# Rescheduling of the hidden-layer and last-tile phases of the GNN aggregation kernel, with later loads of the residual input

A Trainium2 kernel in raw Bass, reviewed for correctness before it was run.

## The reference

~~~python
import numpy as np
import jax
import jax.numpy as jnp
def _softmax(x, axis=-1):
    return jax.nn.softmax(x, axis=axis)
def _gelu(x):
    return jax.nn.gelu(x, approximate=True)
def _silu(x):
    return jax.nn.silu(x)
def _sigmoid(x):
    return jax.nn.sigmoid(x)
def _layernorm(x, axis=-1, eps=1e-05):
    m = jnp.mean(x, axis=axis, keepdims=True)
    v = jnp.var(x, axis=axis, keepdims=True)
    return (x - m) / jnp.sqrt(v + eps)
def _scatter_add(tgt, idx, src, axis=0):
    return tgt.at[idx].add(src)
def _segment_sum(src, seg, n):
    return jax.ops.segment_sum(src, seg, n)
kernel_name = 'mk_adj_preln_d1_adj_r2_ccc0b9'
def setup_inputs(seed: int=0):
    np.random.seed(seed)
    _w = jnp.asarray
    def _rec_inputs():
        import jax
        import jax.numpy as jnp
        _gk = jax.random.key(seed)
        x = -0.0002928 + 1 * jax.random.normal(jax.random.fold_in(_gk, 1), (8192, 256), jnp.float32)
        _a = jax.random.bernoulli(jax.random.fold_in(_gk, 2), 0.00195312, (8192, 8192))
        _a = jnp.logical_or(_a, jnp.eye(8192, dtype=bool))
        _af = _a.astype(jnp.float32)
        adj = _af
        return (x, adj)
    x, adj = _rec_inputs()
    def _L0_gnn_setup():
        import jax, jax.numpy as jnp
        import numpy as np
        N = 4096
        F_IN = 256
        F_OUT = 256
        DENSITY = 0.01
        key = jax.random.key(seed)
        k_x, k_adj, k_w, k_b = jax.random.split(key, 4)
        input_features = jax.random.normal(k_x, (N, F_IN), dtype=jnp.float32)
        adj = (jax.random.uniform(k_adj, (N, N)) < DENSITY).astype(jnp.float32)
        idx = jnp.arange(N)
        adj = adj.at[idx, idx].set(1.0)
        W = jax.random.normal(k_w, (F_IN, F_OUT), dtype=jnp.float32) / np.sqrt(F_IN)
        b = jax.random.normal(k_b, (F_OUT,), dtype=jnp.float32) * 0.01
        return {'input_features': input_features, 'adj': adj, 'W': W, 'b': b}
    _L0_gnn_all = _L0_gnn_setup()
    _L0_gnn_in = {k: v for k, v in _L0_gnn_all.items() if k in ('W', 'b')}
    del _L0_gnn_all
    return {'x': x, 'adj': adj, 'L0_gnn_W': _L0_gnn_in['W'], 'L0_gnn_b': _L0_gnn_in['b']}
def reference(x, adj, L0_gnn_W, L0_gnn_b):
    import jax
    import jax.numpy as jnp
    def _L0_gnn_ref(input_features, adj, W, b):
        import jax, jax.numpy as jnp
        import numpy as np
        N = 4096
        F_IN = 256
        F_OUT = 256
        DENSITY = 0.01
        A = (adj != 0).astype(input_features.dtype)
        hidden = input_features @ W + b
        deg = jnp.sum(A, axis=0)
        return A @ hidden / deg[:, None]
    h = jnp.maximum(_layernorm(x, axis=-1), 0.0)
    x = x + _L0_gnn_ref(h, adj, L0_gnn_W, L0_gnn_b)
    return x
_drawn_inputs = setup_inputs
def setup_inputs(seed=0):
    import zlib
    import numpy as np
    out = dict(_drawn_inputs(seed))
    spreads = {}
    factors = {'L0_gnn_b': 6.034}
    for name, (base, spread) in spreads.items():
        noise = np.random.default_rng([zlib.crc32(name.encode()), seed]).standard_normal(out[name].shape)
        drawn = base * np.exp(spread * noise) if base else spread * noise
        out[name] = jnp.asarray(drawn.astype(out[name].dtype))
    for name, factor in factors.items():
        out[name] = (out[name] * factor).astype(out[name].dtype)
    return out
~~~

## The kernel before

This version passed the check below.

~~~python
from contextlib import ExitStack
import numpy as np
import concourse.bass as bass
from concourse import mybir
FP32 = mybir.dt.float32
FP16 = mybir.dt.float16
FP8 = mybir.dt.float8e5
I32 = mybir.dt.int32
U32 = mybir.dt.uint32
U16 = mybir.dt.uint16
U8 = mybir.dt.uint8
ALU = mybir.AluOpType
ACT = mybir.ActivationFunctionType
AX = mybir.AxisListType
P = 128
QUADS = 4
QP = P // QUADS
MASK_INT = 4
MASK_FP8 = 2.0 ** -14
LN_EPS = 1e-5
FP16_TOP = 2.0 ** 14
def gnn_kernel(nc, x, adj, w, b, out):
    N, F = x.shape
    TILES = N // P
    QUARTER = N // QUADS
    CHUNKS = 4
    RUN = QUARTER // CHUNKS
    BLOCKS = RUN // P
    LANES = 4
    GROUPS = N // P
    CG = GROUPS // CHUNKS
    PAIRS = GROUPS // 2
    CP = PAIRS // CHUNKS
    FH = F // P
    SLOTS = 2 * CHUNKS
    BODIES = TILES // 2
    SEG = 4
    SEGS = BODIES // SEG
    assert (2 * SEG + 1) * 4 * MASK_INT < 256
    XB = 4
    BATCHES = TILES // XB
    ADJ_X = 2 * CHUNKS
    UNITS = GROUPS // LANES
    LOADS = [(0, 1), (1, 1), (2, 2), (4, 4), (8, 4), (12, 4)]
    assert LOADS[-1][0] + LOADS[-1][1] == UNITS and LANES == 4
    ctx = ExitStack()
    with ctx:
        def sb(name, shape, dt):
            return ctx.enter_context(nc.sbuf_tensor(name, shape, dt))
        def pb(name):
            return ctx.enter_context(nc.psum_tensor(name, [P, 512], FP32))
        def sem(name):
            return ctx.enter_context(nc.semaphore(name))
        h_parts = sb("h_parts", [P, GROUPS, 2 * F], FP16)
        acc = sb("acc", [P, TILES * F], FP32)
        xs = acc[:, :].rearrange("p (g f) -> p g f", f=F)
        adj_in = sb("adj_in", [P, CHUNKS, 4 * RUN], FP32)
        mask = sb("mask", [P, 2, 4 * RUN], U8)
        maskT = sb("maskT", [P, SLOTS, 4 * RUN], FP8)
        counts = sb("counts", [P, CHUNKS, RUN], U8)
        halves = sb("halves", [P, 2 * RUN], U8)
        fours = sb("fours", [P, RUN], U8)
        x_wait = sb("x_wait", [P, XB * F], FP32)
        early = sb("early", [P, 2 * XB * F], FP32)
        rel = early[:, 0:4 * F].rearrange("p (u g f) -> p u g f", u=2, g=2)
        w_sb = early[:, 4 * F:4 * F + FH * F].rearrange("p (h f) -> p h f", h=FH)
        b_all = early[:, 6 * F:7 * F]
        ident = early[:, 7 * F:7 * F + P]
        ones = early[:, 7 * F + P:7 * F + 2 * P]
        assert FH == 2 and 2 * P == F
        col_sum = sb("col_sum", [P, QUARTER], FP16)
        hs = maskT[:, SLOTS - 3:SLOTS, :].bitcast(FP32)
        low = sb("low", [P, 2, F], FP32)
        b_col = sb("b_col", [P, FH], FP32)
        w_top = sb("w_top", [P, FH], FP32)
        bound = sb("bound", [P, FH], FP32)
        pow2 = sb("pow2", [P, FH], FP32)
        scale = sb("scale", [P, FH], FP32)
        unscale_all = sb("unscale_all", [P, F], FP32)
        diag = low[:, :, :].rearrange("p i (h m) -> p i h m", h=FH)
        quad = sb("quad", [P, QUADS], FP16)
        stats = sb("stats", [P, 2 * LANES, 6], FP32)
        mv = sb("mv", [P, GROUPS, 2], FP32)
        veps = sb("veps", [P, GROUPS], FP32)
        rvar = sb("rvar", [P, GROUPS], FP32)
        root = sb("root", [P, GROUPS], FP32)
        newt = sb("newt", [P, 3, LANES], FP32)
        rstd = sb("rstd", [P, GROUPS], FP32)
        shift = sb("shift", [P, GROUPS], FP32)
        rdeg = sb("rdeg", [P, TILES], FP32)
        deg_q = sb("deg_q", [P, TILES], FP32)
        ps_x = [pb("ps_x0"), pb("ps_x1")]
        ps_h = [pb("ps_h0"), pb("ps_h1")]
        ps_y = [pb("ps_y0"), pb("ps_y1")]
        ps_m = pb("ps_m")
        s_adj = [sem(f"adj_loaded{c}") for c in range(CHUNKS)]
        s_x = [sem(f"x_loaded{n}") for n in range(len(LOADS))]
        s_w = sem("w_loaded")
        s_bias = sem("bias_loaded")
        s_const = sem("constants_made")
        s_ident = sem("ident_zeroed")
        s_wT = sem("w_transposed")
        s_scale_step = sem("scale_step")
        s_bcast = sem("scales_broadcast")
        s_ws = sem("weights_scaled")
        s_ln = sem("layernorm_step")
        s_rvar = sem("inverse_variance_ready")
        s_root = sem("root_ready")
        s_rstd = sem("rstd_ready")
        s_stats = sem("unit_statistics")
        s_xn0 = sem("first_group_normalized")
        s_xn = sem("pair_normalized")
        s_xT = sem("pair_transposed")
        s_relu = sem("pair_relu_done")
        s_hid = sem("pair_hidden_in_psum")
        s_hs = sem("pair_hidden_in_sbuf")
        s_hi = sem("pair_value_written")
        s_lo = sem("pair_remainder_written")
        s_mask = sem("mask_made")
        s_maskT = sem("mask_transposed")
        s_halves = sem("half_sums")
        s_fours = sem("sums_over_c")
        s_count = sem("counts_added")
        s_zero = sem("counts_zeroed")
        s_used = sem("maskT_used")
        s_low = sem("low_copied")
        s_acc = sem("tile_added")
        s_unscaled = sem("tile_unscaled")
        s_sums = sem("column_sums_flushed")
        s_deg = sem("degrees_in_psum")
        s_rdeg = sem("degree_step")
        s_xl = [sem(f"x_again{n}") for n in range(BATCHES)]
        s_fin = sem("batch_final")
        s_scaled4 = sem("fourth_tile_scaled")
        s_fin4 = sem("fourth_tile_final")
        s_out = sem("out_stored")
        block = ctx.enter_context(nc.Block())
        adj_v = adj.rearrange("(t c r) (q k n) -> q k r t c n", c=4, r=QP, q=QUADS, k=CHUNKS)
        x_v = x.rearrange("(q b w l) f -> q w b (l f)", q=QUADS, w=QP, l=LANES)
        xs_v = acc[:, :].rearrange("p (b n) -> p b n", n=LANES * F)
        x_rows = x.rearrange("(t p) f -> p t f", p=P)
        out_rows = out.rearrange("(t p) f -> p t f", p=P)
        def x_again(n):
            if n < ADJ_X:
                at = adj_in[:, n // 2, :][:, (n % 2) * XB * F:(n % 2 + 1) * XB * F]
            elif n < ADJ_X + 2:
                at = early[:, (n - ADJ_X) * XB * F:(n - ADJ_X + 1) * XB * F]
            elif n == ADJ_X + 2:
                at = x_wait[:, :]
            elif n == ADJ_X + 3:
                at = mask[:, :, :].bitcast(FP32).rearrange("p k n -> p (k n)")
            elif n < ADJ_X + 6:
                at = maskT[:, 2 * (n - ADJ_X - 4):2 * (n - ADJ_X - 4) + 2, :].bitcast(FP32)\
                    .rearrange("p k n -> p (k n)")
            else:
                return x_again(n - ADJ_X - 6)
            return at.rearrange("p (t f) -> p t f", f=F)
        def stationary(slot, blk, lane):
            return maskT[:, slot, :].rearrange("p (b m l) -> p b m l", b=BLOCKS, l=LANES)[:, blk, :, lane]
        @block.sync
        def _(sp):
            def load_adj(tile, chunk):
                for q in range(QUADS):
                    sp.dma_start(adj_in[QP * q:QP * q + QP, chunk, :].rearrange("r (c n) -> r c n", c=4),
                                 adj_v[q, chunk, :, bass.ds(tile, 1), :, :].rearrange("r t c n -> r (t c) n"))\
                      .then_inc(s_adj[chunk], 16)
            for n, (b0, nb) in enumerate(LOADS):
                for q in range(QUADS):
                    sp.dma_start(xs_v[QP * q:QP * q + QP, b0:b0 + nb, :],
                                 x_v[q, :, b0:b0 + nb, :]).then_inc(s_x[n], 16)
                if n >= 3:
                    load_adj(0, n - 3)
            load_adj(0, CHUNKS - 1)
            def load_tiles(first, end):
                with sp.Fori(first, end) as tile:
                    for k in range(CHUNKS):
                        sp.wait_ge(s_mask, tile * CHUNKS + (k + 1 - CHUNKS))
                        load_adj(tile, k)
            def load_x(n):
                sp.dma_start(x_again(n), x_rows[:, XB * n:XB * (n + 1), :]).then_inc(s_xl[n], 16)
            load_tiles(1, 2 * SEG)
            sp.wait_ge(s_hs, PAIRS)
            for n in range(ADJ_X, ADJ_X + 3):
                load_x(n)
            load_tiles(2 * SEG, TILES)
            for n in range(ADJ_X):
                if n % 2 == 0:
                    sp.wait_ge(s_mask, (TILES - 1) * CHUNKS + n // 2 + 1)
                load_x(n)
            sp.wait_ge(s_sums, SEGS)
            load_x(ADJ_X + 3)
            for n in range(BATCHES):
                if n in (1, 2):
                    sp.wait_ge(s_used, (TILES - 2) * CHUNKS + 2 * n)
                    load_x(ADJ_X + 3 + n)
                sp.wait_ge(s_fin, n + 1)
                if n < BATCHES - 1:
                    sp.wait_ge(s_fin4, n + 1)
                end = XB * (n + 1) if n < BATCHES - 1 else TILES - 1
                sp.dma_start(out_rows[:, XB * n:end, :], xs[:, XB * n:end, :]).then_inc(s_out, 16)
                if n + ADJ_X + 6 < BATCHES:
                    load_x(n + ADJ_X + 6)
            sp.wait_ge(s_fin, BATCHES + 1)
            sp.dma_start(out_rows[:, TILES - 1:TILES, :], xs[:, TILES - 1:TILES, :]).then_inc(s_out, 16)
            sp.wait_ge(s_out, 16 * (BATCHES + 1))
        @block.gpsimd
        def _(pool):
            nc.gpsimd.memset(ident, 0.0).then_inc(s_ident, 1)
            pool.wait_ge(s_ident, 1)
            nc.gpsimd.affine_select(out=ident, in_=ident, compare_op=ALU.not_equal, fill=1.0,
                                    base=0, pattern=[[-1, P]], channel_multiplier=1).then_inc(s_const, 1)
            nc.gpsimd.memset(ones, 1.0).then_inc(s_const, 1)
            nc.gpsimd.memset(counts[:, :, :].bitcast(U32), 0)
            nc.gpsimd.memset(col_sum[:, :], 0.0).then_inc(s_zero, 1)
            def remainder(u):
                pool.wait_ge(s_hi, u + 1)
                nc.gpsimd.tensor_tensor(h_parts[:, 2 * u:2 * u + 2, F:2 * F],
                                        hs[:, u % 3, :].rearrange("p (g f) -> p g f", g=2),
                                        h_parts[:, 2 * u:2 * u + 2, 0:F], ALU.subtract).then_inc(s_lo, 1)
            for u in range(PAIRS):
                remainder(u)
            with pool.Fori(0, TILES - 2) as tile:
                pool.wait_ge(s_acc, tile + 1)
                nc.gpsimd.tensor_tensor(acc[:, bass.ds(tile * F, F)], acc[:, bass.ds(tile * F, F)],
                                        unscale_all[:, :], ALU.mult).then_inc(s_unscaled, 1)
            for n in range(BATCHES - 1):
                tile = XB * n + XB - 1
                pool.wait_ge(s_xl[n], 16)
                pool.wait_ge(s_scaled4, n + 1)
                nc.gpsimd.tensor_tensor(xs[:, tile, :], xs[:, tile, :], x_again(n)[:, XB - 1, :],
                                        ALU.add).then_inc(s_fin4, 1)
        @block.scalar
        def _(act):
            act.dma_start(w_sb, w.rearrange("(h p) f -> p h f", p=P)).then_inc(s_w, 16)
            act.dma_start(b_all, b.rearrange("(o f) -> o f", o=1).broadcast_to([P, F]))\
               .then_inc(s_bias, 16)
            act.dma_start(b_col[:, :], b.rearrange("(h p) -> p h", p=P),
                          allow_slow_non_contiguous=True).then_inc(s_bias, 16)
            def take_root(m):
                act.wait_ge(s_rvar, m + 1)
                nc.scalar.activation(root[:, LANES * m:LANES * (m + 1)], rvar[:, LANES * m:LANES * (m + 1)],
                                     ACT.Sqrt).then_inc(s_root, 1)
            def normalize(u):
                if u % 2 == 0:
                    act.wait_ge(s_rstd, u // 2 + 1)
                for g in (2 * u, 2 * u + 1):
                    if g % LANES:
                        last = nc.scalar.activation(xs[:, g, :], xs[:, g, :], ACT.Identity,
                                                    bias=shift[:, g:g + 1], scale=rstd[:, g:g + 1])
                last.then_inc(s_xn, 1)
            def rectify(u):
                act.wait_ge(s_xT, u + 1)
                if u >= 2:
                    act.wait_ge(s_hid, u - 1)
                nc.scalar.activation(rel[:, u % 2, :, :], ps_x[u % 2][:, :].rearrange("p (g f) -> p g f", g=2),
                                     ACT.Relu).then_inc(s_relu, 1)
            def value(u):
                act.wait_ge(s_hs, u + 1)
                nc.scalar.activation(h_parts[:, 2 * u:2 * u + 2, 0:F],
                                     hs[:, u % 3, :].rearrange("p (g f) -> p g f", g=2),
                                     ACT.Copy).then_inc(s_hi, 1)
            take_root(0)
            normalize(0)
            normalize(1)
            for m in range(UNITS):
                rectify(2 * m)
                if m + 1 < UNITS:
                    take_root(m + 1)
                if m > 0:
                    value(2 * m - 1)
                rectify(2 * m + 1)
                if m + 1 < UNITS:
                    normalize(2 * m + 2)
                value(2 * m)
                if m + 1 < UNITS:
                    normalize(2 * m + 3)
            value(PAIRS - 1)
            def copy_low(tile, bank, first):
                act.wait_ge(s_used, tile * CHUNKS + CHUNKS)
                if not first:
                    act.wait_ge(s_acc, tile - 1)
                nc.scalar.activation(low[:, bank, :], ps_y[bank][:, F:2 * F], ACT.Copy).then_inc(s_low, 1)
            for bank in range(2):
                copy_low(bank, bank, True)
            with act.Fori(1, BODIES - 1) as body:
                for bank in range(2):
                    copy_low(body * 2 + bank, bank, False)
            act.wait_ge(s_rdeg, 2)
            for n in range(BATCHES - 1):
                if n == (BATCHES - 1) // 2:
                    copy_low(TILES - 2, 0, False)
                tile = XB * n + XB - 1
                act.wait_ge(s_unscaled, tile + 1)
                nc.scalar.activation(xs[:, tile, :], xs[:, tile, :], ACT.Copy,
                                     scale=rdeg[:, tile:tile + 1]).then_inc(s_scaled4, 1)
            copy_low(TILES - 1, 1, False)
        @block.vector
        def _(dve):
            nc.vector.memset(quad[:, :], 0.0).then_inc(s_scale_step, 1)
            dve.wait_ge(s_scale_step, 1)
            for q in range(QUADS):
                nc.vector.memset(quad[QP * q:QP * (q + 1), q:q + 1], 1.0)
            scale_steps = [1]
            def scale_step(ins):
                scale_steps[0] += 1
                ins.then_inc(s_scale_step, 1)
            def scale_wait():
                dve.wait_ge(s_scale_step, scale_steps[0])
            def diagonal(i, h):
                return nc.vector.tensor_scalar(diag[:, i, h, :], ident, (scale, pow2)[i][:, h:h + 1], None, ALU.mult)
            def scale_weights():
                dve.wait_ge(s_bcast, 1)
                for h in range(FH):
                    nc.vector.tensor_tensor(w_sb[:, h, :], w_sb[:, h, :], ps_m[:, 0:F], ALU.mult)
                nc.vector.tensor_tensor(b_all, b_all, ps_m[:, 0:F], ALU.mult)
                assert FP16_TOP * MASK_FP8 == 1.0
                nc.vector.tensor_copy(unscale_all[:, :], ps_m[:, F:2 * F]).then_inc(s_ws, 1)
            ln_steps = [0]
            def ln_step(ins):
                ln_steps[0] += 1
                ins.then_inc(s_ln, 1)
            def ln_wait():
                dve.wait_ge(s_ln, ln_steps[0])
            def statistics(m, i):
                if i == 0:
                    for n, (m0, _) in enumerate(LOADS):
                        if m == m0:
                            dve.wait_ge(s_x[n], 16 * QUADS)
                ins = nc.vector.bn_stats(stats[:, LANES * (m % 2) + i, :], xs[:, LANES * m + i, :])
                if i == LANES - 1:
                    ins.then_inc(s_stats, 1)
            def aggregate(m):
                dve.wait_ge(s_stats, m + 1)
                for i in range(LANES):
                    last = nc.vector.bn_aggr(mv[:, LANES * m + i, :], stats[:, LANES * (m % 2) + i, :])
                ln_step(last)
            def rows(t, m):
                return t[:, LANES * m:LANES * (m + 1)]
            def add_eps(m):
                ln_wait()
                ln_step(nc.vector.tensor_scalar(rows(veps, m), mv[:, LANES * m:LANES * (m + 1), 1], LN_EPS, None,
                                                ALU.add))
            def invert(m):
                ln_wait()
                nc.vector.reciprocal(rows(rvar, m), rows(veps, m)).then_inc(s_rvar, 1)
            def newton_square(m):
                dve.wait_ge(s_root, m + 1)
                ln_step(nc.vector.tensor_tensor(newt[:, 0, :], rows(root, m), rows(root, m), ALU.mult))
            def newton_times(m):
                ln_wait()
                ln_step(nc.vector.tensor_tensor(newt[:, 1, :], newt[:, 0, :], rows(veps, m), ALU.mult))
            def newton_factor(m):
                ln_wait()
                ln_step(nc.vector.tensor_scalar(newt[:, 2, :], newt[:, 1, :], -0.5, 1.5, ALU.mult, ALU.add))
            def newton_end(m):
                ln_wait()
                ln_step(nc.vector.tensor_tensor(rows(rstd, m), rows(root, m), newt[:, 2, :], ALU.mult))
            def shift_by(m):
                ln_wait()
                nc.vector.scalar_tensor_tensor(out=rows(shift, m), in0=mv[:, LANES * m:LANES * (m + 1), 0],
                                               scalar=-1.0, in1=rows(rstd, m),
                                               op0=ALU.mult, op1=ALU.mult).then_inc(s_rstd, 1)
            def normalize_first(m):
                g = LANES * m
                nc.vector.tensor_scalar(xs[:, g, :], xs[:, g, :], mv[:, g, 0:1], rstd[:, g:g + 1],
                                        ALU.subtract, ALU.mult).then_inc(s_xn0, 1)
            def add_bias(u):
                dve.wait_ge(s_hid, u + 1)
                if u >= 3:
                    dve.wait_ge(s_lo, u - 2)
                nc.vector.tensor_tensor(hs[:, u % 3, :].rearrange("p (g f) -> p g f", g=2),
                                        ps_h[u % 2][:, :].rearrange("p (g f) -> p g f", g=2),
                                        b_all[:, None, :].broadcast_to([P, 2, F]), ALU.add).then_inc(s_hs, 1)
            def make_mask(tile, k):
                dve.wait_ge(s_adj[k], tile * (16 * QUADS) + 16 * QUADS)
                nc.vector.tensor_scalar(mask[:, k % 2, :], adj_in[:, k, :], 0.0, float(MASK_INT),
                                        ALU.not_equal, ALU.mult).then_inc(s_mask, 1)
            def transpose_mask(tile, parity, k, refill):
                if refill:
                    dve.wait_ge(s_used, tile * CHUNKS + (k + 1 - SLOTS))
                nc.vector.transpose(
                    maskT[:, parity * CHUNKS + k, :].bitcast(U32).rearrange("p (b c r) -> p b c r", b=BLOCKS, c=4),
                    mask[:, k % 2, :].bitcast(U32).rearrange("p (c b w) -> p b c w", c=4, b=BLOCKS))\
                  .then_inc(s_maskT, 1)
            def halve(k):
                m16 = mask[:, k % 2, :].bitcast(U16)
                nc.vector.tensor_tensor(halves[:, :].bitcast(U16), m16[:, 0:RUN], m16[:, RUN:2 * RUN],
                                        ALU.add).then_inc(s_halves, 1)
            def quarter(n):
                h16 = halves[:, :].bitcast(U16)
                dve.wait_ge(s_halves, n + 1)
                nc.vector.tensor_tensor(fours[:, :].bitcast(U16), h16[:, 0:RUN // 2], h16[:, RUN // 2:RUN],
                                        ALU.add).then_inc(s_fours, 1)
            def count(n, k):
                dve.wait_ge(s_fours, n + 1)
                nc.vector.tensor_tensor(counts[:, k, :].bitcast(U16), counts[:, k, :].bitcast(U16),
                                        fours[:, :].bitcast(U16), ALU.add).then_inc(s_count, 1)
            def do_chunk(tile, parity, k, refill, count_before=True):
                make_mask(tile, k)
                if count_before:
                    count(tile * CHUNKS + (k - 1), (k - 1) % CHUNKS)
                dve.wait_ge(s_mask, tile * CHUNKS + (k + 1))
                halve(k)
                transpose_mask(tile, parity, k, refill)
                quarter(tile * CHUNKS + k)
            def add_low(tile, bank):
                dve.wait_ge(s_low, tile + 1)
                nc.vector.tensor_tensor(acc[:, bass.ds(tile * F, F)], ps_y[bank][:, 0:F], low[:, bank, :],
                                        ALU.add).then_inc(s_acc, 1)
            def flush(seg, last):
                dve.wait_ge(s_count, seg * (2 * SEG * CHUNKS) + (2 * SEG * CHUNKS - 1 + last))
                wide = col_sum[:, :].rearrange("p (k n) -> p k n", k=CHUNKS)
                nc.vector.tensor_tensor(wide, wide, counts[:, :, :], ALU.add).then_inc(s_sums, 1)
                if not last:
                    dve.wait_ge(s_sums, seg + 1)
                    nc.vector.memset(counts[:, :, :].bitcast(U32), 0).then_inc(s_zero, 1)
                    dve.wait_ge(s_zero, seg + 2)
            def body_steps(body):
                for parity in range(2):
                    for k in range(CHUNKS):
                        do_chunk(body * 2 + parity, parity, k, True)
                    add_low(body * 2 + (parity - 2), parity)
            dve.wait_ge(s_bias, 32)
            scale_step(nc.vector.scalar_tensor_tensor(out=bound[:, :], in0=b_col[:, :], scalar=-1.0,
                                                      in1=b_col[:, :], op0=ALU.mult, op1=ALU.max))
            dve.wait_ge(s_wT, 1)
            scale_step(nc.vector.tensor_reduce(w_top[:, :], ps_x[0][:, :].rearrange("p (h k) -> p h k", h=FH),
                                               AX.X, ALU.max, apply_absolute_value=True))
            statistics(0, 0)
            scale_wait()
            scale_step(nc.vector.scalar_tensor_tensor(out=bound[:, :], in0=w_top[:, :], scalar=float(F),
                                                      in1=bound[:, :], op0=ALU.mult, op1=ALU.add))
            statistics(0, 1)
            scale_wait()
            scale_step(nc.vector.tensor_scalar(bound[:, :], bound[:, :], 2.0 ** -100, None, ALU.max))
            statistics(0, 2)
            scale_wait()
            scale_step(nc.vector.tensor_scalar(pow2[:, :].bitcast(I32), bound[:, :].bitcast(I32), 0x7F800000, None,
                                               ALU.bitwise_and))
            statistics(0, 3)
            scale_wait()
            scale_step(nc.vector.reciprocal(scale[:, :], pow2[:, :]))
            aggregate(0)
            scale_wait()
            scale_step(nc.vector.tensor_scalar(scale[:, :], scale[:, :], FP16_TOP, None, ALU.mult))
            add_eps(0)
            dve.wait_ge(s_const, 1)
            diagonal(1, 0)
            invert(0)
            diagonal(1, 1)
            scale_wait()
            diagonal(0, 0)
            newton_square(0)
            scale_step(diagonal(0, 1))
            newton_times(0)
            newton_factor(0)
            newton_end(0)
            shift_by(0)
            normalize_first(0)
            scale_weights()
            for i in range(LANES):
                statistics(1, i)
            for m in range(UNITS):
                ahead, after = m + 1 < UNITS, m + 2 < UNITS
                if ahead:
                    aggregate(m + 1)
                if after:
                    statistics(m + 2, 0)
                if ahead:
                    add_eps(m + 1)
                if after:
                    statistics(m + 2, 1)
                if ahead:
                    invert(m + 1)
                if m == 0:
                    dve.wait_ge(s_zero, 1)
                else:
                    add_bias(2 * m - 1)
                if ahead:
                    newton_square(m + 1)
                if after:
                    statistics(m + 2, 2)
                if ahead:
                    newton_times(m + 1)
                if after:
                    statistics(m + 2, 3)
                if ahead:
                    newton_factor(m + 1)
                    newton_end(m + 1)
                    shift_by(m + 1)
                    normalize_first(m + 1)
                add_bias(2 * m)
                chunk, part = m // BLOCKS, m % BLOCKS
                if chunk > 0 and part == 1:
                    make_mask(0, chunk - 1)
                    if chunk > 1:
                        count(chunk - 2, chunk - 2)
                elif chunk > 0 and part == 2:
                    halve(chunk - 1)
                    transpose_mask(0, 0, chunk - 1, False)
                elif chunk > 0 and part == 3:
                    quarter(chunk - 1)
                    if m == UNITS - 1:
                        do_chunk(0, 0, CHUNKS - 1, False)
            do_chunk(1, 1, 0, False)
            add_bias(PAIRS - 1)
            dve.wait_ge(s_lo, PAIRS)
            for k in range(1, CHUNKS):
                do_chunk(1, 1, k, False)
            with dve.Fori(1, SEG) as body:
                body_steps(body)
            flush(0, False)
            with dve.Fori(1, SEGS - 1) as seg:
                with dve.Fori(0, SEG) as r:
                    body_steps(seg * SEG + r)
                flush(seg, False)
            with dve.Fori((SEGS - 1) * SEG, BODIES) as body:
                body_steps(body)
            count(TILES * CHUNKS - 1, CHUNKS - 1)
            flush(SEGS - 1, True)
            dve.wait_ge(s_deg, 1)
            nc.vector.tensor_scalar(deg_q[:, :].rearrange("p (q b) -> p b q", q=QUADS),
                                    ps_m[:, 0:TILES].rearrange("p (b q) -> p b q", q=QUADS),
                                    1.0 / MASK_INT, None, ALU.mult).then_inc(s_rdeg, 1)
            dve.wait_ge(s_rdeg, 1)
            nc.vector.reciprocal(rdeg[:, :], deg_q[:, :]).then_inc(s_rdeg, 1)
            dve.wait_ge(s_rdeg, 2)
            def finish(tile):
                return nc.vector.scalar_tensor_tensor(
                    out=xs[:, tile, :], in0=xs[:, tile, :], scalar=rdeg[:, tile:tile + 1],
                    in1=x_again(tile // XB)[:, tile % XB, :], op0=ALU.mult, op1=ALU.add)
            def unscale(tile):
                dve.wait_ge(s_acc, tile + 1)
                nc.vector.tensor_tensor(xs[:, tile, :], xs[:, tile, :], unscale_all[:, :], ALU.mult)\
                  .then_inc(s_unscaled, 1)
            for n in range(BATCHES - 1):
                dve.wait_ge(s_xl[n], 16)
                dve.wait_ge(s_unscaled, XB * (n + 1) - 1)
                for t in range(XB - 1):
                    last = finish(XB * n + t)
                last.then_inc(s_fin, 1)
            dve.wait_ge(s_unscaled, TILES - 2)
            add_low(TILES - 2, 0)
            unscale(TILES - 2)
            dve.wait_ge(s_xl[BATCHES - 1], 16)
            finish(TILES - 4)
            finish(TILES - 3)
            dve.wait_ge(s_unscaled, TILES - 1)
            finish(TILES - 2).then_inc(s_fin, 1)
            add_low(TILES - 1, 1)
            unscale(TILES - 1)
            dve.wait_ge(s_unscaled, TILES)
            finish(TILES - 1).then_inc(s_fin, 1)
        @block.tensor
        def _(pe):
            pe.wait_ge(s_const, 1)
            pe.wait_ge(s_w, 16)
            for fh in range(FH):
                for kh in range(FH):
                    last = nc.tensor.transpose(ps_x[0][:, (fh * FH + kh) * P:(fh * FH + kh + 1) * P],
                                               w_sb[:, kh, fh * P:(fh + 1) * P], ident)
            last.then_inc(s_wT, 1)
            pe.wait_ge(s_const, 2)
            pe.wait_ge(s_scale_step, 9)
            for i in range(2):
                for h in range(FH):
                    last = nc.tensor.matmul(ps_m[:, (i * FH + h) * P:(i * FH + h + 1) * P], ones,
                                            diag[:, i, h, :], start=True, stop=True)
            last.then_inc(s_bcast, 1)
            def transpose_pair(u):
                pe.wait_ge(s_xn0, u // 2 + 1)
                pe.wait_ge(s_xn, u + 1)
                if u >= 2:
                    pe.wait_ge(s_relu, u - 1)
                for g in range(2):
                    for h in range(FH):
                        last = nc.tensor.transpose(ps_x[u % 2][:, (g * FH + h) * P:(g * FH + h + 1) * P],
                                                   xs[:, 2 * u + g, h * P:(h + 1) * P], ident)
                last.then_inc(s_xT, 1)
            def multiply_pair(u):
                pe.wait_ge(s_relu, u + 1)
                if u == 0:
                    pe.wait_ge(s_ws, 1)
                if u >= 2:
                    pe.wait_ge(s_hs, u - 1)
                for g in range(2):
                    for h in range(FH):
                        last = nc.tensor.matmul(ps_h[u % 2][:, g * F:(g + 1) * F],
                                                rel[:, u % 2, g, h * P:(h + 1) * P], w_sb[:, h, :],
                                                start=(h == 0), stop=(h == FH - 1))
                last.then_inc(s_hid, 1)
            def hidden(k):
                for u in range(k * CP, (k + 1) * CP):
                    transpose_pair(u)
                    if u > k * CP:
                        multiply_pair(u - 1)
                multiply_pair((k + 1) * CP - 1)
            def multiply_chunk(tile, parity, k, reuse):
                pe.wait_ge(s_maskT, tile * CHUNKS + (k + 1))
                if k == 0 and reuse:
                    pe.wait_ge(s_acc, tile - 1)
                nc.tensor.nop(nofuse=True)
                for blk in range(BLOCKS):
                    for lane in range(LANES):
                        g = (k * BLOCKS + blk) * LANES + lane
                        last = nc.tensor.matmul(ps_y[parity][:, :], stationary(parity * CHUNKS + k, blk, lane),
                                                h_parts[:, g, :], start=(g == 0), stop=(g == GROUPS - 1))
                last.then_inc(s_used, 1)
            hidden(0)
            for k in range(1, CHUNKS):
                hidden(k)
                pe.wait_ge(s_lo, k * CP)
                multiply_chunk(0, 0, k - 1, False)
            pe.wait_ge(s_lo, PAIRS)
            multiply_chunk(0, 0, CHUNKS - 1, False)
            for k in range(CHUNKS):
                multiply_chunk(1, 1, k, False)
            with pe.Fori(1, BODIES - 1) as body:
                for parity in range(2):
                    for k in range(CHUNKS):
                        multiply_chunk(body * 2 + parity, parity, k, True)
            for k in range(CHUNKS):
                if k == CHUNKS - 2:
                    pe.wait_ge(s_sums, SEGS)
                    for blk in range(QUARTER // P):
                        last = nc.tensor.matmul(ps_m[:, QUADS * blk:QUADS * (blk + 1)],
                                                col_sum[:, blk * P:(blk + 1) * P], quad[:, :],
                                                start=True, stop=True)
                    last.then_inc(s_deg, 1)
                multiply_chunk(TILES - 2, 0, k, True)
            for k in range(CHUNKS):
                multiply_chunk(TILES - 1, 1, k, True)
_INS = ["x", "adj", "L0_gnn_W", "L0_gnn_b"]
def kernel(**inputs):
    import concourse.bacc as bacc
    from concourse.bass_utils import run_bass_kernel_spmd
    nc = bacc.Bacc("TRN2", target_bir_lowering=False, num_devices=1)
    arrays, args = {}, []
    for name in _INS:
        a = np.ascontiguousarray(inputs[name])
        arrays[f"in_{name}_dram"] = a
        args.append(nc.dram_tensor(f"in_{name}_dram", a.shape, mybir.dt.from_np(a.dtype), kind="ExternalInput").ap())
    out = nc.dram_tensor("out_0_dram", inputs["x"].shape, FP32, kind="ExternalOutput").ap()
    gnn_kernel(nc, *args, out)
    r = run_bass_kernel_spmd(nc, [arrays], core_ids=[0])
    return r.results[0]["out_0_dram"]
~~~

## The change

The change shortens the two ends of the kernel. At the start, the tensor engine runs one continuous software pipeline over all 32 pairs, and the vector engine prepares the last mask chunk of tile 0 earlier, between its bias additions. At the end, the last tile's counting runs ahead of its last two mask transposes, so the column sums and degrees are ready before the final two tiles are multiplied. Three residual-input loads move later in the adjacency stream, and the load into `mask` now waits for the last mask transpose.

~~~diff
--- before.py
+++ after.py
@@ -177,18 +177,18 @@
                         sp.wait_ge(s_mask, tile * CHUNKS + (k + 1 - CHUNKS))
                         load_adj(tile, k)
             def load_x(n):
                 sp.dma_start(x_again(n), x_rows[:, XB * n:XB * (n + 1), :]).then_inc(s_xl[n], 16)
-            load_tiles(1, 2 * SEG)
+            load_tiles(1, 4 * SEG)
             sp.wait_ge(s_hs, PAIRS)
             for n in range(ADJ_X, ADJ_X + 3):
                 load_x(n)
-            load_tiles(2 * SEG, TILES)
+            load_tiles(4 * SEG, TILES)
             for n in range(ADJ_X):
                 if n % 2 == 0:
                     sp.wait_ge(s_mask, (TILES - 1) * CHUNKS + n // 2 + 1)
                 load_x(n)
-            sp.wait_ge(s_sums, SEGS)
+            sp.wait_ge(s_maskT, TILES * CHUNKS)
             load_x(ADJ_X + 3)
             for n in range(BATCHES):
                 if n in (1, 2):
                     sp.wait_ge(s_used, (TILES - 2) * CHUNKS + 2 * n)
@@ -497,14 +497,21 @@
                         count(chunk - 2, chunk - 2)
                 elif chunk > 0 and part == 2:
                     halve(chunk - 1)
                     transpose_mask(0, 0, chunk - 1, False)
+                    if chunk == CHUNKS - 1:
+                        quarter(chunk - 1)
+                        make_mask(0, chunk)
+                        count(chunk - 1, chunk - 1)
                 elif chunk > 0 and part == 3:
-                    quarter(chunk - 1)
-                    if m == UNITS - 1:
-                        do_chunk(0, 0, CHUNKS - 1, False)
+                    if chunk < CHUNKS - 1:
+                        quarter(chunk - 1)
+                    else:
+                        halve(chunk)
+                        transpose_mask(0, 0, chunk, False)
+                        quarter(chunk)
+            add_bias(PAIRS - 1)
             do_chunk(1, 1, 0, False)
-            add_bias(PAIRS - 1)
             dve.wait_ge(s_lo, PAIRS)
             for k in range(1, CHUNKS):
                 do_chunk(1, 1, k, False)
             with dve.Fori(1, SEG) as body:
@@ -513,12 +520,27 @@
             with dve.Fori(1, SEGS - 1) as seg:
                 with dve.Fori(0, SEG) as r:
                     body_steps(seg * SEG + r)
                 flush(seg, False)
-            with dve.Fori((SEGS - 1) * SEG, BODIES) as body:
+            with dve.Fori((SEGS - 1) * SEG, BODIES - 1) as body:
                 body_steps(body)
+            for k in range(CHUNKS):
+                do_chunk(TILES - 2, 0, k, True)
+            add_low(TILES - 4, 0)
+            for k in range(CHUNKS):
+                n = (TILES - 1) * CHUNKS + k
+                make_mask(TILES - 1, k)
+                count(n - 1, (k - 1) % CHUNKS)
+                dve.wait_ge(s_mask, n + 1)
+                halve(k)
+                if k in range(1, CHUNKS - 1):
+                    transpose_mask(TILES - 1, 1, k - 1, True)
+                quarter(n)
             count(TILES * CHUNKS - 1, CHUNKS - 1)
             flush(SEGS - 1, True)
+            transpose_mask(TILES - 1, 1, CHUNKS - 2, True)
+            transpose_mask(TILES - 1, 1, CHUNKS - 1, True)
+            add_low(TILES - 3, 1)
             dve.wait_ge(s_deg, 1)
             nc.vector.tensor_scalar(deg_q[:, :].rearrange("p (q b) -> p b q", q=QUADS),
                                     ps_m[:, 0:TILES].rearrange("p (b q) -> p b q", q=QUADS),
                                     1.0 / MASK_INT, None, ALU.mult).then_inc(s_rdeg, 1)
@@ -588,14 +610,8 @@
                         last = nc.tensor.matmul(ps_h[u % 2][:, g * F:(g + 1) * F],
                                                 rel[:, u % 2, g, h * P:(h + 1) * P], w_sb[:, h, :],
                                                 start=(h == 0), stop=(h == FH - 1))
                 last.then_inc(s_hid, 1)
-            def hidden(k):
-                for u in range(k * CP, (k + 1) * CP):
-                    transpose_pair(u)
-                    if u > k * CP:
-                        multiply_pair(u - 1)
-                multiply_pair((k + 1) * CP - 1)
             def multiply_chunk(tile, parity, k, reuse):
                 pe.wait_ge(s_maskT, tile * CHUNKS + (k + 1))
                 if k == 0 and reuse:
                     pe.wait_ge(s_acc, tile - 1)
@@ -605,32 +621,34 @@
                         g = (k * BLOCKS + blk) * LANES + lane
                         last = nc.tensor.matmul(ps_y[parity][:, :], stationary(parity * CHUNKS + k, blk, lane),
                                                 h_parts[:, g, :], start=(g == 0), stop=(g == GROUPS - 1))
                 last.then_inc(s_used, 1)
-            hidden(0)
-            for k in range(1, CHUNKS):
-                hidden(k)
-                pe.wait_ge(s_lo, k * CP)
-                multiply_chunk(0, 0, k - 1, False)
+            transpose_pair(0)
+            for u in range(PAIRS):
+                if u + 1 < PAIRS:
+                    transpose_pair(u + 1)
+                multiply_pair(u)
+                k = (u + 1) // CP
+                if (u + 1) % CP == 0 and k > 1:
+                    pe.wait_ge(s_lo, (k - 1) * CP)
+                    multiply_chunk(0, 0, k - 2, False)
             pe.wait_ge(s_lo, PAIRS)
             multiply_chunk(0, 0, CHUNKS - 1, False)
             for k in range(CHUNKS):
                 multiply_chunk(1, 1, k, False)
             with pe.Fori(1, BODIES - 1) as body:
                 for parity in range(2):
                     for k in range(CHUNKS):
                         multiply_chunk(body * 2 + parity, parity, k, True)
-            for k in range(CHUNKS):
-                if k == CHUNKS - 2:
-                    pe.wait_ge(s_sums, SEGS)
-                    for blk in range(QUARTER // P):
-                        last = nc.tensor.matmul(ps_m[:, QUADS * blk:QUADS * (blk + 1)],
-                                                col_sum[:, blk * P:(blk + 1) * P], quad[:, :],
-                                                start=True, stop=True)
-                    last.then_inc(s_deg, 1)
-                multiply_chunk(TILES - 2, 0, k, True)
-            for k in range(CHUNKS):
-                multiply_chunk(TILES - 1, 1, k, True)
+            pe.wait_ge(s_sums, SEGS)
+            for blk in range(QUARTER // P):
+                last = nc.tensor.matmul(ps_m[:, QUADS * blk:QUADS * (blk + 1)],
+                                        col_sum[:, blk * P:(blk + 1) * P], quad[:, :],
+                                        start=True, stop=True)
+            last.then_inc(s_deg, 1)
+            for parity in range(2):
+                for k in range(CHUNKS):
+                    multiply_chunk(TILES - 2 + parity, parity, k, True)
 _INS = ["x", "adj", "L0_gnn_W", "L0_gnn_b"]
 def kernel(**inputs):
     import concourse.bacc as bacc
     from concourse.bass_utils import run_bass_kernel_spmd
~~~

## The check

The check is the build for the chip, then a run in the instruction-level simulator with its race detector on. The run must end, and the outputs must be finite and agree with the reference within bounds. The ways it can end:

A. it passes
B. a data race: two accesses to the same memory (SBUF, PSUM or DRAM) that nothing orders, a PSUM bank conflict among them
C. a semaphore race: a wait that different increments can meet, or an increment or clear that is not ordered with a wait and can change what the wait sees
D. deadlock or hang: instructions wait on each other for ever, whether the build finds the cycle, the simulator stops, or the run times out
E. NaN or inf turns up in an output or on the way
F. wrong values: finite, but they differ from the reference by more than the check allows
G. a read of memory that was never written or still holds another tile's data, or an access out of bounds
H. the build refuses the kernel: no space, an operand or instruction that the hardware rules do not allow, or a check of the builder such as low-precision accumulation
I. the chip stops the program with an error

## The review, before the run

Constants: TILES=64, CHUNKS=4, PAIRS=32, CP=8, UNITS=16, BODIES=32, SEGS=8, SLOTS=8.

**PE pipeline.** `transpose_pair(u + 1)` now precedes `multiply_pair(u)` across chunk borders.
- It needs `s_relu >= u`, and rectify(u-1) depends only on earlier PE work.
- `normalize(2m+2)` follows rectify(2m+1) and `normalize(2m+3)` follows value(2m). Neither needs a later PE step, so there is no cycle.
- Tile-0 chunks 0, 1, 2 run after u=15, 23, 31 with `s_lo` at 8, 16, 24, which matches the groups they read.
- `ps_x`, `ps_h` and `rel` alternate under the same waits as before.

**Tail counts.**
- The body loop ends after tile 61. Tile 62 waits `s_used >= 241+k`, which is tile 60's chunk k.
- add_low(60) precedes tile 63, and PE tile 62 needs `s_acc >= 61`: met.
- The last flush needs `s_count >= 256`: met by `count(255)`.
- PE waits `s_sums >= 8` after tile 61. The flush needs nothing from tile 62, so it cannot deadlock.
- The late transposes need `s_used >= 247` and `248`, both from tile 61. add_low(61) needs `s_low >= 62`, also from tile 61.

**Residual loads.**
- `s_hs >= 32` still covers every reader of `early`.
- `sp.wait_ge(s_maskT, TILES * CHUNKS)` covers the last reader of `mask`; `halve` precedes it on the same queue.
- The maskT loads wait for `s_used` 250 and 252: safe.

**hs over maskT slots 5–7.** `add_bias(31)` moved ahead of `do_chunk(1,1,0)`, which writes slot 4. Slots 5–7 wait for `s_lo >= 32`: safe.

**Mask buffers in the tail.**
- Chunk 0 is transposed in trip k=1 before `make_mask(63,2)` overwrites `mask[0]`. Chunk 1 follows the same pattern, so values are right in program order.
- No completion covers this overwrite. `quarter(253)` waits for halve(1), issued before the transpose, and the covering `s_fours` wait comes after `make_mask`. It is a same-engine write after read with program order only.

**Tile 0, chunk 3: least trust.** The old code used `do_chunk`, which has `dve.wait_ge(s_mask, ...)` between `make_mask` and `halve`. The new code issues `make_mask(0, chunk)` at m=14 and `halve(chunk)` at m=15 with no `s_mask` wait. The vector order is quarter(2), make_mask(0,3), count(2,2), add_bias(29), add_bias(30), halve(3), transpose(0,0,3). The waits in between are:
- `s_fours >= 3`, from quarter(2), which was issued before make_mask.
- `s_hid >= 30` and `31`. multiply_pair(29) and (30) need `s_hs >= 28` and `29`, so at most add_bias(28), also earlier.
- `s_lo >= 27` and `28`, reaching back to add_bias(27).
- `s_relu`, `s_xn` and `s_xn0` behind these go back to add_bias(28) at most, also earlier.

None implies that make_mask(0,3) has completed. For chunks 0 to 2 the bare `halve(chunk - 1)` is safe, because the next unit's `aggregate` and `ln_wait` wait on an instruction issued after the mask. At m=15 `ahead` is false and those waits vanish.

The Trainium skill's VectorE page says the drain does not make a same-engine read-after-write safe and that a semaphore does. It also measured that one intervening op removes the stale read, so wrong values are unlikely. A detector working from semaphores would still report `mask[:, 1, :]`. The old code waits on every such dependency (`s_halves`, `s_fours`, `s_ln`), even with another instruction in between.

**Numerics, shapes and space.** Arithmetic, shapes and allocations are unchanged. Semaphore indices still equal instruction order (halve(3) is the fourth increment of `s_halves`).

A 25%, B 67%, C 2%, D 3%, E 0%, F 2%, G 0.5%, H 0.5%, I 0%.

Forecast: B

## The result

The version failed with a data race.

~~~text
RaceCondition: Single-core race (core 0)
READ(mask) without proper synchronization with prior op WRITE(mask) which is DVE instruction #320, but this READ is only synchronized with DVE instructions through #319.
Prior Instruction I-1358 : DVE TensorScalarPtr wait:S[adj_loaded3]>=64 out=[dt.uint8@mask_set+2048:[[4096, 128], [1, 2048]]] in=[dt.float32@adj_in_set+6144:[[8192, 128], [1, 2048]], 0, 4] op0=AluOpType.not_equal reverse0=False op1=AluOpType.mult reverse1=False apply_transpose=False is_tensor_scalar_addr=False is_scalar_tensor_tensor=False is_tensor_tensor_scan=False negate_second_output=False  update:S[mask_made]++1
Current Instruction I-1367 : DVE TensorTensor out=[dt.uint16@halves_set:[[512, 128], [1, 512]]] in=[dt.uint16@mask_set+1024:[[2048, 128], [1, 512]], dt.uint16@mask_set+1536:[[2048, 128], [1, 512]]] op=AluOpType.add  update:S[half_sums]++1
~~~

## The repair

A later version passed the same check. Against the failing version:

~~~diff
--- before.py
+++ after.py
@@ -506,6 +506,7 @@
                     if chunk < CHUNKS - 1:
                         quarter(chunk - 1)
                     else:
+                        dve.wait_ge(s_mask, CHUNKS)
                         halve(chunk)
                         transpose_mask(0, 0, chunk, False)
                         quarter(chunk)
@@ -528,6 +529,8 @@
             add_low(TILES - 4, 0)
             for k in range(CHUNKS):
                 n = (TILES - 1) * CHUNKS + k
+                if k >= 2:
+                    dve.wait_ge(s_maskT, n - 1)
                 make_mask(TILES - 1, k)
                 count(n - 1, (k - 1) % CHUNKS)
                 dve.wait_ge(s_mask, n + 1)
~~~

## Which parts matter

Each of these was run through the same check:

- only the part of the repair at lines 509 to 509 (from `halve(chunk)`) of the failing version: failed with a data race ("RaceCondition: Single-core race (core 0) / WRITE(mask) without proper synchronization with prior op READ(mask) which is DVE instruction #1650, but this WRITE is only synchronized with DVE instructions through #1649. / Prior Instruction I-1963 : DVE StreamTranspose wait:S[maskT_used]>=245 out=[dt.uint32@maskT_set+2048:[[4096, 128], [1, 512]]] in=[dt.uint32@mask_set:[[1024, 128], [32, 4], [128, 4], [1, 32]]]  update:S[mask_transposed]++1")
- only the part of the repair at lines 531 to 531 (from `make_mask(TILES - 1, k)`) of the failing version: failed with a data race, as before

## Why

The vector engine alternates `mask[:, 0, :]` and `mask[:, 1, :]`. The failing version dropped the completion order on this buffer in two places.

**First fault, tile 0, chunk 3.** The prior instruction waits `adj_loaded3>=64` and writes `mask_set+2048`, which is `mask[:, 1, :]`, so it is `make_mask(0, chunk)` with `chunk` = 3. The current instruction is `halve(chunk)`, reading the same bytes as uint16 from element 1024.

Before the change, `do_chunk(0, 0, CHUNKS - 1, False)` ran this step, with `dve.wait_ge(s_mask, tile * CHUNKS + (k + 1))` between the two. The change split it over units and left that wait out. BLOCKS is 4, so the mask is made at m=14 and halved at m=15. The vector order is quarter(2), make_mask(0,3), count(2,2), add_bias(29), add_bias(30), halve(3).

- `count` waits `s_fours` for 3, which is quarter(2), issued directly before the mask. This fits "only synchronized with DVE instructions through #319" with the mask as #320.
- `add_bias(30)` waits `s_hid` for 31. multiply_pair(30) needs `s_hs` at 29, which is add_bias(28), issued before the mask. Its `s_lo` wait reaches back only to add_bias(27).
- For chunks 0 to 2 the next unit's `add_eps` calls `ln_wait()` on an aggregate issued after the mask. At m=15 `ahead` is false and no such wait exists.

**Second fault, last tile.** With only the first wait added, the tool reports a WRITE of `mask` against a StreamTranspose READ. That transpose waits `S[maskT_used]>=245`. For tile 63, k=0 the formula gives 252 + 1 - 8 = 245, and its input starts at `mask_set`, so it is transpose_mask(63,1,0). The next write to that half is make_mask(63,2). The printed message omits the current instruction, so this last step comes from the code.

In `do_chunk`, transpose(k) precedes quarter(k), and the next trip's `count` waits for quarter(k) before mask half k%2 is written again. The tail delays the transpose by one trip. Trip k=1 issues halve(1), transpose(0), quarter(253), and then trip k=2 issues make_mask(63,2). Of the waits passed by then, the one that covers the newest vector instruction is quarter(253)'s wait for `s_halves` at 254, which is halve(1). That fits #1649, with the transpose as #1650. The `count` that waits on quarter(253) comes after the overwrite. Trip k=3 has the same shape for `mask[:, 1, :]`; no message names it.

**The repair.** `dve.wait_ge(s_mask, CHUNKS)` waits for the fourth mask increment, which is make_mask(0,3). `dve.wait_ge(s_maskT, n - 1)` under `if k >= 2:` waits for 253 at n=254 and 254 at n=255, which are tile 63's transposes of chunks 0 and 1. These are the last readers of the halves about to be overwritten. Both are real completion waits, so they supply the missing order and do not merely hide it from the check.

The part runs show both are needed. The first alone moves the failure to the tail, and the second alone leaves the first race. With both, the version passes, so the tensor-engine pipeline, the moved residual loads, the moved `add_bias(PAIRS - 1)` and the earlier degree product stay unchanged in a passing kernel.

**Not settled.** The runs stopped at the race, so nothing shows whether the values were wrong. The two trips covered by `k >= 2` were not tested separately.

## On a chip

For the first fault it is probably mainly the checker that objects, though no chip run is shown. The Trainium skill's VectorE page says the pipeline drain does not make a same-engine read-after-write safe, but in the cases it measured one intervening vector op removes the stale read, and three stand between the mask write and `halve(3)`. For the tail's overwrite after a read, with only `quarter(253)` between, nothing shown measures it.

## The review in hindsight

The review was right, on the instruction pair the tool first reported. The deciding step was listing each wait between `make_mask(0, chunk)` and `halve(chunk)` and tracing every one back to an instruction issued before the mask, including the loss of `ahead` at m=15.

Two flaws are real. It found the tail hazard, with the right reason that `quarter(253)` waits only for halve(1), but left it as "a same-engine write after read with program order only" and did not say the detector would report it. The part run shows that it does, so that was a second independent failure.

It also credited "the next unit's `aggregate` and `ln_wait`" for chunks 0 to 2. The wait in `aggregate` is on statistics issued before the mask; the `ln_wait` in `add_eps`, which waits on the aggregate itself, is the first wait that covers it.

## What to carry to other kernels

When a fused step such as `do_chunk` is split or reordered, list every wait it contained and every order it gave implicitly, and find each again in the new sequence. Do this for writes after reads too: delaying a reader by one trip can move it past the wait that protected its buffer. The race detector here asks for a wait or an explicit drain even between conflicting instructions of the vector engine, with other instructions in between. After finding one missing wait, keep looking: here each fix alone still failed.
